# A change to a kernel

A Trainium2 kernel in raw Bass. Each change is traced through the code before it is run; then its result is given, and at the end why.

## The inputs

The reference program's inputs, by name, type and shape:

~~~text
x: float32 [128, 128, 384]
adj: float32 [128, 128, 128]
L0_gnn_wq: float32 [384, 384]
L0_gnn_bq: float32 [384]
L0_gnn_wk: float32 [384, 384]
L0_gnn_bk: float32 [384]
L0_gnn_wv: float32 [384, 384]
L0_gnn_bv: float32 [384]
L0_gnn_wo: float32 [384, 384]
L0_gnn_bo: float32 [384]
L0_gnn_w1: float32 [384, 1536]
L0_gnn_b1: float32 [1536]
L0_gnn_w2: float32 [1536, 384]
L0_gnn_b2: float32 [384]
L0_gnn_alpha1: float32 [384]
L0_gnn_gamma1: float32 [384]
L0_gnn_alpha2: float32 [384]
L0_gnn_gamma2: float32 [384]
~~~

## The kernel

This version passes the check below.

~~~python
from contextlib import ExitStack
import concourse.bass as bass
from concourse import mybir
F32 = mybir.dt.float32
F32R = mybir.dt.float32r
ALU = mybir.AluOpType
ACT = mybir.ActivationFunctionType
AX = mybir.AxisListType
P = 128
PAIR = 2
HEADS = 8
HALF = 64
TILE = 32
HI, LO = 0, 1
PASSES = ((LO, HI), (HI, LO), (HI, HI))
RMS_EPS = 1e-6
LN_EPS = 1e-5
STAGE_SLOTS = 6
EARLY_PLACES = 13
LAG_SCORES, LAG_ATTN, LAG_FF = 1, 2, 3
def build_layer(nc, x, adj, wq, bq, wk, bk, wv, bv, wo, bo, w1, b1, w2, b2,
                alpha1, gamma1, alpha2, gamma2, out):
    graphs, nodes, d = x.shape
    f = w1.shape[1]
    rest = d // HEADS - TILE
    groups = graphs // PAIR
    toks = PAIR * nodes
    dh = d // HEADS
    kd = d // P
    hp = HEADS // 2
    fc = f // P
    scale = float(dh) ** -0.5
    slots = groups + LAG_FF
    last = groups - 1
    assert nodes == P and kd * P == d and HEADS == 8 and 2 * rest == TILE and dh <= HALF
    ctx = ExitStack()
    with ctx:
        def sb(name, shape, dt=F32):
            return ctx.enter_context(nc.sbuf_tensor(name, shape, dt))
        def ps(name, cols):
            return ctx.enter_context(nc.psum_tensor(name, [P, cols], F32))
        def sem(name):
            return ctx.enter_context(nc.semaphore(name))
        def sems(name, n):
            return [sem(f"{name}{i}") for i in range(n)]
        ctx.enter_context(nc.allow_non_contiguous_dma(reason="biases laid out by partition, once"))
        wq_s = sb("wq_s", [P, 2, kd, d], F32R)
        wk_s = sb("wk_s", [P, 2, kd, d], F32R)
        wo_s = sb("wo_s", [P, 2, kd, d], F32R)
        w1_s = sb("w1_s", [P, 2, kd, f], F32R)
        w2_s = sb("w2_s", [P, 2, fc, d], F32R)
        stage = sb("stage", [P, STAGE_SLOTS, d])
        rows = sb("rows", [P, 7, d])
        BO, BV, B2, ALPHA1, GAMMA1, ALPHA2, GAMMA2 = range(7)
        ident = sb("ident", [P, P])
        x_in = sb("x_in", [P, PAIR, d])
        x_last = sb("x_last", [P, PAIR, d])
        bias = sb("bias", [P, PAIR, P])
        Q, K = 0, 1
        qk_flat = sb("qk_flat", [P, 2, kd, toks])
        qk = sb("qk", [P, 2, hp, toks])
        v_first = sb("v_first", [P, 2, PAIR, HEADS, TILE])
        v_rest = sb("v_rest", [P, 2, PAIR, HEADS, TILE])
        probs = sb("probs", [P, PAIR, HEADS, P])
        x1 = sb("x1", [P, 2, PAIR, d])
        h_raw = sb("h_raw", [P, 2, 2 * toks])
        y = sb("y", [P, PAIR, d])
        squares = sb("squares", [P, d])
        bq_col = sb("bq_col", [P, kd])
        bk_col = sb("bk_col", [P, kd])
        b1_col = sb("b1_col", [P, fc])
        neg_half = sb("neg_half", [P, 1])
        neg_max = sb("neg_max", [P, PAIR, HEADS])
        row_sum = sb("row_sum", [P, PAIR, HEADS])
        row_inv = sb("row_inv", [P, PAIR, HEADS])
        sb("gap_a", [P, 80])
        xT = sb("xT", [P, 2, kd, toks], F32R)
        x1T = sb("x1T", [P, 2, kd, toks], F32R)
        sb("gap_b", [P, 40])
        wv_s = sb("wv_s", [P, 2, kd, d], F32R)
        sb("gap_c", [P, 8])
        ctxT = sb("ctxT", [P, PAIR, 2, kd, P], F32R)
        h = sb("h", [P, 2, fc, toks], F32R)
        sum_sq1 = sb("sum_sq1", [P, PAIR])
        sum_sq2 = sb("sum_sq2", [P, PAIR])
        mean_sq1 = sb("mean_sq1", [P, PAIR])
        mean_sq2 = sb("mean_sq2", [P, PAIR])
        inv_rms1 = sb("inv_rms1", [P, PAIR])
        inv_rms2 = sb("inv_rms2", [P, PAIR])
        stats = sb("stats", [P, PAIR, 6])
        mean_var = sb("mean_var", [P, PAIR, 2])
        var_eps = sb("var_eps", [P, PAIR])
        inv_std = sb("inv_std", [P, PAIR])
        ps_att = [ps("ps_att0", HEADS * P), ps("ps_att1", HEADS * P)]
        ps_rows = [ps("ps_rows0", 512), ps("ps_rows1", 512)]
        ps_work = [ps("ps_work0", 512), ps("ps_work1", 512)]
        stage_loaded = sems("stage_loaded", STAGE_SLOTS + EARLY_PLACES)
        weight_hi = sem("weight_hi")
        weight_split = sem("weight_split")
        cols_loaded = sem("cols_loaded")
        bv_loaded = sem("bv_loaded")
        rows_loaded = sem("rows_loaded")
        pads_zeroed = sem("pads_zeroed")
        bq_scaled = sem("bq_scaled")
        ident_zeroed = sem("ident_zeroed")
        ident_ready = sem("ident_ready")
        x_in_loaded = sem("x_in_loaded")
        x_res_loaded = sem("x_res_loaded")
        x_last_loaded = sem("x_last_loaded")
        bias_loaded = sem("bias_loaded")
        y_stored = sem("y_stored")
        xT_done = sems("xT_done", 2)
        xT_hi = sems("xT_hi", 2)
        xT_lo = sems("xT_lo", 2)
        qk_done, qk_ready = sems("qk_done", 3), sems("qk_ready", 3)
        qk_moved = sem("qk_moved")
        v_done, v_ready = sems("v_done", PAIR), sems("v_ready", PAIR)
        scores_done = sems("scores_done", PAIR)
        scores_biased = sems("scores_biased", PAIR)
        max_ready = sems("max_ready", PAIR)
        exp_ready = sems("exp_ready", PAIR)
        inv_ready = sems("inv_ready", PAIR)
        probs_ready = sems("probs_ready", PAIR)
        probsT_done = sems("probsT_done", PAIR)
        probsT_ready = sems("probsT_ready", PAIR)
        ctx_done = sems("ctx_done", PAIR)
        ctx_hi = sems("ctx_hi", PAIR)
        ctx_lo = sems("ctx_lo", PAIR)
        attn_done = sems("attn_done", PAIR)
        x_res_biased = sem("x_res_biased")
        res1_ready = sems("res1_ready", PAIR)
        sq1_ready = sems("sq1_ready", PAIR)
        ms1_ready = sems("ms1_ready", PAIR)
        rms1_ready = sems("rms1_ready", PAIR)
        x1_scaled = sems("x1_scaled", PAIR)
        x1_ready = sems("x1_ready", PAIR)
        x1_b2_ready = sem("x1_b2_ready")
        x1T_done = sems("x1T_done", 2)
        x1T_hi = sems("x1T_hi", 2)
        x1T_lo = sems("x1T_lo", 2)
        up_done = sems("up_done", fc // 2)
        silu_ready = sems("silu_ready", fc // 2)
        h_hi = sems("h_hi", fc // 2)
        h_lo = sems("h_lo", fc // 2)
        down_done = sems("down_done", PAIR)
        x_last_biased = sem("x_last_biased")
        res2_ready = sems("res2_ready", PAIR)
        sq2_ready = sems("sq2_ready", PAIR)
        ms2_ready = sems("ms2_ready", PAIR)
        rms2_ready = sems("rms2_ready", PAIR)
        y_scaled = sems("y_scaled", PAIR)
        y_summed = sems("y_summed", PAIR)
        stats_ready = sems("stats_ready", PAIR)
        var_ready = sems("var_ready", PAIR)
        var_eps_ready = sems("var_eps_ready", PAIR)
        std_ready = sems("std_ready", PAIR)
        y_ready = sems("y_ready", PAIR)
        units = []
        places = STAGE_SLOTS + EARLY_PLACES
        loads_of_place = [0] * places
        def staged_at(n):
            return n if n < places else (n - places) % STAGE_SLOTS
        probs_words = probs[:].rearrange("p b h n -> p (b h n)")
        h_words = h_raw[:].rearrange("p a n -> p (a n)")
        early_places = [probs_words[:, i * d:(i + 1) * d] for i in range(5)] + [
            y[:, 0, :], y[:, 1, :], h_words[:, 0:d], h_words[:, d:2 * d],
            x1[:, 1, 0, :], x1[:, 1, 1, :], x_last[:, 0, :], x_last[:, 1, :]]
        def staging(n):
            i = staged_at(n)
            return stage[:, i, :] if i < STAGE_SLOTS else early_places[i - STAGE_SLOTS]
        def unit(loads, parts):
            i = staged_at(len(units))
            loads_of_place[i] += len(loads)
            units.append((loads, parts[HI], parts[LO], 16 * loads_of_place[i]))
        for w_dram, w_sb in ((wq, wq_s), (wk, wk_s), (wv, wv_s)):
            for kb in range(kd):
                unit([(0, P, w_dram[kb * P:(kb + 1) * P, :])], [w_sb[:, part, kb, :] for part in (HI, LO)])
        proj_units = len(units)
        wo_rows = wo.rearrange("(h e) n -> h e n", e=dh)
        for c in range(2):
            unit([(j * TILE, TILE, wo_rows[4 * c + j, 0:TILE, :]) for j in range(4)],
                 [wo_s[:, part, c, :] for part in (HI, LO)])
        unit([(j * rest, rest, wo_rows[j, TILE:dh, :]) for j in range(HEADS)],
             [wo_s[:, part, 2, :] for part in (HI, LO)])
        out_units = len(units)
        for kb in range(kd):
            for n in range(0, f, d):
                unit([(0, P, w1[kb * P:(kb + 1) * P, n:n + d])], [w1_s[:, part, kb, n:n + d] for part in (HI, LO)])
        up_units = len(units)
        for m in range(fc):
            unit([(0, P, w2[m * P:(m + 1) * P, :])], [w2_s[:, part, m, :] for part in (HI, LO)])
        wk_from = kd
        wv_from, wo_from, w1_from, w2_from = 2 * kd, proj_units, out_units, up_units
        loads_due = {(0, 1): range(wo_from, w1_from + 4), (1, 0): range(w1_from + 4, w2_from),
                     (2, 1): range(w2_from, w2_from + 6), (3, 1): range(w2_from + 6, len(units))}
        splits_due = {(0, "queries"): range(wk_from), (0, "keys"): range(wk_from, wv_from),
                      (0, "values"): range(wv_from, wo_from), (0, "end"): range(wo_from, w1_from),
                      (1, "softmax"): range(w1_from, w1_from + 4), (2, "softmax"): range(w1_from + 4, w2_from),
                      (3, "softmax"): range(w2_from, w2_from + 4),
                      (3, 0): range(w2_from + 4, w2_from + 5), (3, 1): range(w2_from + 5, w2_from + 6),
                      (3, 2): range(w2_from + 6, w2_from + 8), (3, 3): range(w2_from + 8, w2_from + 10),
                      (3, 4): range(w2_from + 10, len(units))}
        n_cols, n_rows = 3, 6
        moves = []
        for head in range(HEADS):
            at = 0
            while at < dh:
                c, p0 = divmod(head * dh + at, P)
                n = min(dh - at, P - p0)
                moves.append((p0, c, head % 2 * HALF + at, head // 2, n))
                at += n
        def place(head):
            return head % 2 * hp + head // 2
        def live(g):
            return 0 <= g < groups
        def through(g, each=1):
            return (g + 1) * each
        x_banks = (ps_work[1][:, 0:2 * toks], ps_work[0][:, 0:toks])
        x1_banks = (ps_att[0][:, 0:2 * toks], ps_att[0][:, 2 * toks:3 * toks])
        def run_slots(slot):
            for t in range(slots + 1):
                slot(t)
        def group_rows(ap, g):
            return ap[g * PAIR:(g + 1) * PAIR].rearrange("b n e -> n b e")
        block = ctx.enter_context(nc.Block())
        @block.sync
        def _(sp):
            def load_x(g):
                if live(g - 1 - LAG_ATTN):
                    for b in range(PAIR):
                        sp.wait_ge(res1_ready[b], through(g - 1 - LAG_ATTN))
                elif live(g - 1):
                    for i in range(2):
                        sp.wait_ge(xT_done[i], through(g - 1))
                sp.dma_start(x_in[:], group_rows(x, g)).then_inc(x_in_loaded, 16)
            def load_residual(g):
                if live(g + LAG_ATTN):
                    for i in range(2):
                        sp.wait_ge(xT_done[i], through(g + LAG_ATTN))
                else:
                    for b in range(PAIR):
                        sp.wait_ge(res1_ready[b], through(g - 1))
                sp.dma_start(x_in[:], group_rows(x, g)).then_inc(x_res_loaded, 16)
            def load_weights(n):
                i = staged_at(n)
                if n >= places + STAGE_SLOTS:
                    sp.wait_ge(weight_split, n - STAGE_SLOTS + 1)
                elif n >= places:
                    sp.wait_ge(weight_split, i + 1)
                for p0, rows_n, src in units[n][0]:
                    sp.dma_start(staging(n)[p0:p0 + rows_n, :], src).then_inc(stage_loaded[i], 16)
            load_x(0)
            for n in range(wk_from, wo_from):
                load_weights(n)
            sp.dma_start(rows[:, BV, :], bv.partition_broadcast(P)).then_inc(bv_loaded, 16)
            def slot_program(t):
                g_attn, g_ff, g_out = t - LAG_ATTN, t - LAG_FF, t - LAG_FF - 1
                if live(g_attn):
                    load_residual(g_attn)
                elif live(t + 1):
                    load_x(t + 1)
                if t == 1:
                    for i, row in ((BO, bo), (ALPHA1, alpha1), (GAMMA1, gamma1), (B2, b2), (ALPHA2, alpha2),
                                   (GAMMA2, gamma2)):
                        sp.dma_start(rows[:, i, :], row.partition_broadcast(P)).then_inc(rows_loaded, 16)
                for n in loads_due.get((t, 0), ()):
                    load_weights(n)
                if live(t):
                    if live(t - 1):
                        sp.wait_ge(scores_biased[PAIR - 1], through(t - 1))
                    sp.dma_start(bias[:], group_rows(adj, t)).then_inc(bias_loaded, 16)
                for n in loads_due.get((t, 1), ()) if t == 0 else ():
                    load_weights(n)
                if live(g_attn) and live(t + 1):
                    load_x(t + 1)
                if live(g_ff):
                    for b in range(PAIR):
                        if live(g_ff - 1):
                            sp.wait_ge(y_summed[b], through(g_ff - 1))
                    if t == LAG_FF:
                        sp.wait_ge(weight_split, places)
                    sp.dma_start(x_last[:], group_rows(x, g_ff)).then_inc(x_last_loaded, 16)
                if live(t):
                    if live(t - 1):
                        sp.wait_ge(scores_done[PAIR - 1], through(t - 1))
                    for i in range(3):
                        sp.wait_ge(qk_ready[i], through(t))
                    for p0, c, to, pair, n in moves if t > 0 else moves[:len(moves) // 2]:
                        sp.dma_start(qk[to:to + n, :, pair, :], qk_flat[p0:p0 + n, :, c, :]).then_inc(qk_moved, 16)
                if live(g_out) and g_out < last:
                    for b in range(PAIR):
                        sp.wait_ge(y_ready[b], through(g_out))
                    sp.dma_start(group_rows(out, g_out), y[:]).then_inc(y_stored, 16)
                elif live(g_out):
                    for b in range(PAIR):
                        sp.wait_ge(y_ready[b], through(g_out))
                        sp.dma_start(out[g_out * PAIR + b], y[:, b, :]).then_inc(y_stored, 16)
                for n in loads_due.get((t, 1), ()) if t > 0 else ():
                    load_weights(n)
            run_slots(slot_program)
            sp.wait_ge(y_stored, 16 * (groups - 1 + PAIR))
        @block.gpsimd
        def _(pool):
            pool.memset(v_rest[:], 0.0)
            pool.memset(neg_half[:], -0.5).then_inc(pads_zeroed, 1)
            pool.memset(ident[:], 0.0).then_inc(ident_zeroed, 1)
            pool.wait_ge(ident_zeroed, 1)
            pool.affine_select(out=ident[:], in_=ident[:], compare_op=ALU.not_equal, fill=1.0, base=0,
                               pattern=[[-1, P]], channel_multiplier=1).then_inc(ident_ready, 1)
            pool.wait_ge(rows_loaded, 16 * n_rows)
            pool.wait_ge(pads_zeroed, 1)
            def row(i):
                return rows[:, i, :].unsqueeze(1).to_broadcast([P, PAIR, d])
            def inverse_root(b, source, s_source, g, times, eps, shifted, s_shifted, result, s_result):
                pool.wait_ge(s_source[b], through(g))
                pool.tensor_scalar(shifted[:, b:b + 1], source, times, eps, ALU.mult,
                                   ALU.add).then_inc(s_shifted[b], 1)
                pool.wait_ge(s_shifted[b], through(g))
                pool.tensor_tensor(result[:, b:b + 1], shifted[:, b:b + 1], neg_half[:],
                                   ALU.pow).then_inc(s_result[b], 1)
            def rms1_root(g, b):
                inverse_root(b, sum_sq1[:, b:b + 1], sq1_ready, g, 1.0 / d, RMS_EPS,
                             mean_sq1, ms1_ready, inv_rms1, rms1_ready)
            def rms2_root(g, b):
                inverse_root(b, sum_sq2[:, b:b + 1], sq2_ready, g, 1.0 / d, RMS_EPS,
                             mean_sq2, ms2_ready, inv_rms2, rms2_ready)
            def std_root(g, b):
                inverse_root(b, mean_var[:, b, 1:2], var_ready, g, 1.0, LN_EPS,
                             var_eps, var_eps_ready, inv_std, std_ready)
            def slot_program(t):
                g_attn, g_ff, g_out = t - LAG_ATTN, t - LAG_FF, t - LAG_FF - 1
                if live(g_attn):
                    pool.wait_ge(x_res_loaded, through(g_attn, 16))
                    pool.tensor_tensor(x_in[:], x_in[:], row(BO), ALU.add).then_inc(x_res_biased, 1)
                if live(g_out):
                    rms2_root(g_out, 1)
                if live(g_attn):
                    for b in range(PAIR):
                        rms1_root(g_attn, b)
                if live(g_out):
                    std_root(g_out, 1)
                if live(g_ff):
                    pool.wait_ge(h_lo[fc // 2 - 1], through(g_ff))
                    for i in range(2):
                        pool.wait_ge(x1T_done[i], through(g_ff))
                    pool.tensor_tensor(x1[:, g_ff % 2], x1[:, g_ff % 2], row(B2),
                                       ALU.add).then_inc(x1_b2_ready, 1)
                    pool.wait_ge(x_last_loaded, through(g_ff, 16))
                    pool.tensor_tensor(x_last[:], x_last[:], row(GAMMA2),
                                       ALU.add).then_inc(x_last_biased, 1)
                    rms2_root(g_ff, 0)
                    std_root(g_ff, 0)
            run_slots(slot_program)
        @block.tensor
        def _(pe):
            def passes(ps_out, pairs):
                n = len(PASSES) * len(pairs)
                i = 0
                for stationary, moving in pairs:
                    for sta, mov in PASSES:
                        mm = pe.matmul(ps_out, stationary(sta), moving(mov), start=(i == 0), stop=(i == n - 1))
                        i += 1
                return mm
            def transpose_rows(ps_out, rows_in, blocks, done):
                for i, kb in enumerate(blocks):
                    for b in range(PAIR):
                        at = i * toks + b * P
                        mm = pe.transpose(ps_out[:, at:at + P], rows_in[:, b, kb * P:(kb + 1) * P], ident[:])
                mm.then_inc(done, 1)
            def transpose_x(g):
                pe.wait_ge(x_in_loaded, through(g, 16))
                for i, blocks in enumerate(((0, 1), (2,))):
                    if live(g - LAG_FF - 1):
                        pe.wait_ge(silu_ready[fc // 2 - 2 + i], through(g - LAG_FF - 1))
                    elif live(g - 1):
                        pe.wait_ge(v_ready[i], through(g - 1))
                    transpose_rows(x_banks[i], x_in, blocks, xT_done[i])
            def transpose_probs(g, b):
                pe.wait_ge(probs_ready[b], through(g, 2))
                if b == 0 and g == last:
                    for i in range(2):
                        pe.wait_ge(x1T_lo[i], through(g - 1))
                for head in range(HEADS):
                    mm = pe.transpose(ps_att[b][:, head * P:(head + 1) * P], probs[:, b, head, :], ident[:])
                mm.then_inc(probsT_done[b], 1)
            def transpose_x1(g):
                for b in range(PAIR):
                    pe.wait_ge(x1_ready[b], through(g))
                if g == last - 1:
                    pe.wait_ge(scores_biased[0], through(last))
                else:
                    pe.wait_ge(probsT_ready[0], through(min(g + 1, last)))
                for i, blocks in enumerate(((0, 1), (2,))):
                    transpose_rows(x1_banks[i], x1[:, g % 2], blocks, x1T_done[i])
            def context(g, b):
                pe.wait_ge(probsT_ready[b], through(g))
                pe.wait_ge(v_ready[b], through(g))
                if live(g + LAG_ATTN):
                    pe.wait_ge(xT_lo[1 - b], through(g + LAG_ATTN))
                else:
                    pe.wait_ge(silu_ready[fc // 2 - 1 - b], through(g + LAG_ATTN - LAG_FF - 1))
                for side in range(2):
                    for pair in range(hp):
                        head = 2 * pair + side
                        pe.matmul(ps_work[b][pair * TILE:(pair + 1) * TILE, 2 * P:3 * P], v_rest[:, g % 2, b, head, :],
                                  probs[:, b, place(head), :], start=(side == 0), stop=(side == 1))
                for head in range(HEADS):
                    p0, at = head % 4 * TILE, head // 4 * P
                    mm = pe.matmul(ps_work[b][p0:p0 + TILE, at:at + P], v_first[:, g % 2, b, head, :],
                                   probs[:, b, place(head), :], start=True, stop=True)
                mm.then_inc(ctx_done[b], 1)
            def scores(g, b):
                if b == 0:
                    pe.wait_ge(qk_moved, through(g, 16 * len(moves)))
                if live(g - 1):
                    pe.wait_ge(probsT_ready[b], through(g - 1))
                if b == 0 and live(g + LAG_SCORES - LAG_FF):
                    for i in range(2):
                        pe.wait_ge(x1T_lo[i], through(g + LAG_SCORES - LAG_FF))
                for head in range(HEADS):
                    c, p0 = head // 2, head % 2 * HALF
                    at = place(head) * P
                    mm = pe.matmul(ps_att[b][:, at:at + P],
                                   qk[p0:p0 + dh, Q, c, b * P:(b + 1) * P],
                                   qk[p0:p0 + dh, K, c, b * P:(b + 1) * P],
                                   start=True, stop=True)
                mm.then_inc(scores_done[b], 1)
            def output_product(g, b):
                if live(g + LAG_ATTN - LAG_FF - 1):
                    pe.wait_ge(res2_ready[b], through(g + LAG_ATTN - LAG_FF - 1))
                pe.wait_ge(ctx_lo[b], through(g))
                passes(ps_rows[b][:, 0:d], [
                    (lambda part, c=c: ctxT[:, b, part, c, :], lambda part, c=c: wo_s[:, part, c, :])
                    for c in range(kd)]).then_inc(attn_done[b], 1)
            def project_qk(g):
                for i in range(2):
                    pe.wait_ge(xT_lo[i], through(g))
                for n, blocks in enumerate((((wq_s, 0), (wq_s, 1)), ((wq_s, 2), (wk_s, 0)),
                                            ((wk_s, 1), (wk_s, 2)))):
                    if g == 0 and n < 2:
                        pe.wait_ge(weight_split, (n + 1) * kd)
                    if n == 2:
                        pe.wait_ge(qk_ready[0], through(g))
                    for j, (w, c) in enumerate(blocks):
                        mm = passes(ps_work[n % 2][:, j * toks:(j + 1) * toks], [
                            (lambda part, kb=kb: w[:, part, kb, c * P:(c + 1) * P],
                             lambda part, kb=kb: xT[:, part, kb, :]) for kb in range(kd)])
                    mm.then_inc(qk_done[n], 1)
            def project_v(g, b):
                if g == 0 and b == 0:
                    pe.wait_ge(weight_split, proj_units)
                pe.wait_ge(qk_ready[b + 1], through(g))
                passes(ps_work[1 - b][:, 0:d], [
                    (lambda part, kb=kb: xT[:, part, kb, b * P:(b + 1) * P],
                     lambda part, kb=kb: wv_s[:, part, kb, :]) for kb in range(kd)]).then_inc(v_done[b], 1)
            def up(g):
                for i in range(2):
                    pe.wait_ge(x1T_lo[i], through(g))
                for m in range(fc // 2):
                    if m >= 2:
                        pe.wait_ge(silu_ready[m - 2], through(g))
                    elif live(g + LAG_FF):
                        pe.wait_ge(v_ready[m], through(g + LAG_FF))
                    elif g == last:
                        pe.wait_ge(silu_ready[fc // 2 - 2 + m], through(g - 1))
                    for j in range(2):
                        mm = passes(ps_work[(m + 1) % 2][:, j * toks:(j + 1) * toks], [
                            (lambda part, kb=kb: w1_s[:, part, kb, (2 * m + j) * P:(2 * m + j + 1) * P],
                             lambda part, kb=kb: x1T[:, part, kb, :]) for kb in range(kd)])
                    mm.then_inc(up_done[m], 1)
            def down(g, b):
                if live(g + LAG_FF - LAG_ATTN):
                    pe.wait_ge(res1_ready[b], through(g + LAG_FF - LAG_ATTN))
                elif live(g - 1):
                    pe.wait_ge(res2_ready[b], through(g - 1))
                for m in range(fc):
                    if b == 0 and m % 2 == 0:
                        pe.wait_ge(h_lo[m // 2], through(g))
                    if b == 0 and g == 0:
                        pe.wait_ge(weight_split, up_units + m + 1)
                    for i, (sta, mov) in enumerate(PASSES):
                        mm = pe.matmul(ps_rows[b][:, 0:d], h[:, sta, m, b * P:(b + 1) * P], w2_s[:, mov, m, :],
                                       start=(m == 0 and i == 0), stop=(m == fc - 1 and i == len(PASSES) - 1))
                mm.then_inc(down_done[b], 1)
            def slot_program(t):
                g_scores, g_attn, g_ff = t - LAG_SCORES, t - LAG_ATTN, t - LAG_FF
                if t == 0:
                    transpose_x(0)
                if g_attn == last:
                    for b in range(PAIR):
                        transpose_probs(last, b)
                if live(g_attn):
                    for b in range(PAIR):
                        context(g_attn, b)
                if live(g_scores):
                    for b in range(PAIR):
                        scores(g_scores, b)
                if live(g_attn):
                    if g_attn == 0:
                        pe.wait_ge(weight_split, out_units)
                    for b in range(PAIR):
                        output_product(g_attn, b)
                if live(t):
                    project_qk(t)
                    for b in range(PAIR):
                        project_v(t, b)
                if live(g_ff):
                    if g_ff == 0:
                        pe.wait_ge(weight_split, up_units)
                    up(g_ff)
                elif live(t + 1):
                    transpose_x(t + 1)
                if live(g_scores) and g_scores < last:
                    for b in range(PAIR):
                        transpose_probs(g_scores, b)
                if live(g_ff) and live(t + 1):
                    transpose_x(t + 1)
                if live(g_attn):
                    transpose_x1(g_attn)
                if live(g_ff):
                    for b in range(PAIR):
                        down(g_ff, b)
            pe.wait_ge(ident_ready, 1)
            pe.wait_ge(pads_zeroed, 1)
            run_slots(slot_program)
        @block.scalar
        def _(act):
            def weights_hi(t, point):
                for n in splits_due.get((t, point), ()):
                    _, hi, _, loaded = units[n]
                    act.wait_ge(stage_loaded[staged_at(n)], loaded)
                    act.activation(hi, staging(n), ACT.Copy).then_inc(weight_hi, 1)
            for n in range(wk_from):
                act.dma_start(staging(n), units[n][0][0][2]).then_inc(stage_loaded[staged_at(n)], 16)
            for col, src in ((bq_col, bq), (bk_col, bk), (b1_col, b1)):
                act.dma_start(col[:], src.rearrange("(c p) -> p c", p=P)).then_inc(cols_loaded, 16)
            def transposed_hi(g, i, ps_in, done, xT_out, ready):
                blocks = 2 - i
                act.wait_ge(done[i], through(g))
                act.activation(xT_out[:, HI, 2 * i:2 * i + blocks, :].rearrange("p c n -> p (c n)"),
                               ps_in[:, 0:blocks * toks], ACT.Copy).then_inc(ready[i], 1)
            def probsT_out(g, b):
                act.wait_ge(probsT_done[b], through(g))
                act.activation(probs[:, b].rearrange("p h n -> p (h n)"), ps_att[b][:],
                               ACT.Copy).then_inc(probsT_ready[b], 1)
            def context_hi(g, b):
                act.wait_ge(ctx_done[b], through(g))
                act.activation(ctxT[:, b, HI].rearrange("p c n -> p (c n)"), ps_work[b][:, 0:d],
                               ACT.Copy).then_inc(ctx_hi[b], 1)
            def exponentials(g, b):
                act.wait_ge(max_ready[b], through(g))
                for head in range(HEADS):
                    e = act.activation(probs[:, b, head, :], probs[:, b, head, :], ACT.Exp,
                                       bias=neg_max[:, b, head:head + 1], accum_out=row_sum[:, b, head:head + 1])
                    if head % hp == hp - 1:
                        e.then_inc(exp_ready[b], 1)
            def squares_after(done, g):
                if live(g):
                    act.wait_ge(done, through(g))
            def attention_squares(g, b):
                act.wait_ge(res1_ready[b], through(g))
                if b == 1:
                    squares_after(sq1_ready[0], g)
                elif live(g + LAG_ATTN - LAG_FF - 1):
                    squares_after(sq2_ready[1], g + LAG_ATTN - LAG_FF - 1)
                else:
                    squares_after(sq1_ready[1], g - 1)
                act.activation(squares[:], x1[:, g % 2, b, :], ACT.Square,
                               accum_out=sum_sq1[:, b:b + 1]).then_inc(sq1_ready[b], 1)
            def output_squares(g, b):
                act.wait_ge(res2_ready[b], through(g))
                if b == 1:
                    squares_after(sq2_ready[0], g)
                elif live(g + LAG_FF - LAG_ATTN):
                    squares_after(sq1_ready[1], g + LAG_FF - LAG_ATTN)
                else:
                    squares_after(sq2_ready[1], g - 1)
                act.activation(squares[:], y[:, b, :], ACT.Square,
                               accum_out=sum_sq2[:, b:b + 1]).then_inc(sq2_ready[b], 1)
            def queries_out(g, n):
                act.wait_ge(qk_done[n], through(g))
                if n == 0 and live(g - 1):
                    act.wait_ge(qk_moved, through(g - 1, 16 * len(moves)))
                for j, c in enumerate(((0, 1), (2,))[n]):
                    e = act.activation(qk_flat[:, Q, c, :], ps_work[n][:, j * toks:(j + 1) * toks], ACT.Identity,
                                       bias=bq_col[:, c:c + 1], scale=scale)
                if n == 1:
                    e = act.activation(qk_flat[:, K, 0, :], ps_work[1][:, toks:2 * toks], ACT.Identity,
                                       bias=bk_col[:, 0:1])
                e.then_inc(qk_ready[n], 1)
            def silu(g):
                for m in range(fc // 2):
                    act.wait_ge(up_done[m], through(g))
                    if m >= 2:
                        act.wait_ge(h_lo[m - 2], through(g))
                    elif live(g - 1):
                        act.wait_ge(h_lo[fc // 2 - 2 + m], through(g - 1))
                    for j in range(2):
                        e = act.activation(h_raw[:, m % 2, j * toks:(j + 1) * toks],
                                           ps_work[(m + 1) % 2][:, j * toks:(j + 1) * toks], ACT.Silu,
                                           bias=b1_col[:, 2 * m + j:2 * m + j + 1])
                    e.then_inc(silu_ready[m], 1)
                    weights_hi(g + LAG_FF, m)
            def slot_program(t):
                g_scores, g_attn, g_ff, g_out = t - LAG_SCORES, t - LAG_ATTN, t - LAG_FF, t - LAG_FF - 1
                def x_out():
                    for i in range(2):
                        transposed_hi(t + 1, i, x_banks[i], xT_done, xT, xT_hi)
                if t == 0:
                    weights_hi(t, "queries")
                    for i in range(2):
                        transposed_hi(0, i, x_banks[i], xT_done, xT, xT_hi)
                    weights_hi(t, "keys")
                    weights_hi(t, "values")
                if g_attn == last:
                    for b in range(PAIR):
                        probsT_out(last, b)
                if live(g_out):
                    output_squares(g_out, 1)
                if live(g_attn):
                    for b in range(PAIR):
                        context_hi(g_attn, b)
                weights_hi(t, "softmax")
                if t == 0:
                    act.wait_ge(cols_loaded, 16 * n_cols)
                    act.wait_ge(bq_scaled, 1)
                if t <= 1:
                    queries_out(t, 0)
                if live(g_scores):
                    exponentials(g_scores, 0)
                if live(g_attn):
                    attention_squares(g_attn, 0)
                if live(t) and t > 1:
                    queries_out(t, 0)
                if live(g_attn):
                    attention_squares(g_attn, 1)
                if live(t):
                    queries_out(t, 1)
                if live(g_scores) and g_scores < last:
                    exponentials(g_scores, 1)
                if t == 0:
                    for i in range(3):
                        act.wait_ge(qk_ready[i], through(t))
                    for p0, c, to, pair, n in moves[len(moves) // 2:]:
                        act.dma_start(qk[to:to + n, :, pair, :], qk_flat[p0:p0 + n, :, c, :]).then_inc(qk_moved, 16)
                if live(g_ff):
                    act.preload_act_table(ACT.Silu)
                    if g_ff == 0:
                        act.wait_ge(weight_split, places)
                    silu(g_ff)
                elif live(t + 1):
                    x_out()
                weights_hi(t, "end")
                if live(g_scores) and g_scores < last:
                    for b in range(PAIR):
                        probsT_out(g_scores, b)
                if live(g_ff) and live(t + 1):
                    x_out()
                if live(g_attn):
                    for i in range(2):
                        transposed_hi(g_attn, i, x1_banks[i], x1T_done, x1T, x1T_hi)
                if live(g_ff):
                    if live(g_scores + 1) or g_scores == last:
                        act.preload_act_table(ACT.Exp)
                    if g_scores == last:
                        exponentials(last, 1)
                    output_squares(g_ff, 0)
            run_slots(slot_program)
        @block.vector
        def _(dve):
            dve.wait_ge(pads_zeroed, 1)
            def scale_query_bias():
                dve.wait_ge(cols_loaded, 16 * n_cols)
                dve.tensor_scalar(bq_col[:], bq_col[:], scale, None, ALU.mult).then_inc(bq_scaled, 1)
            def weights_lo(t, point):
                for n in splits_due.get((t, point), ()):
                    _, hi, lo, _ = units[n]
                    dve.wait_ge(weight_hi, n + 1)
                    dve.tensor_tensor(lo, staging(n), hi.bitcast(F32),
                                      ALU.subtract).then_inc(weight_split, 1)
            def transposed_lo(g, i, ps_in, hi_ready, xT_out, ready):
                blocks = 2 - i
                dve.wait_ge(hi_ready[i], through(g))
                part = [xT_out[:, p, 2 * i:2 * i + blocks, :].rearrange("p c n -> p (c n)") for p in (HI, LO)]
                dve.tensor_tensor(part[LO], ps_in[:, 0:blocks * toks], part[HI].bitcast(F32),
                                  ALU.subtract).then_inc(ready[i], 1)
            def context_lo(g, b):
                dve.wait_ge(ctx_hi[b], through(g))
                dve.tensor_tensor(ctxT[:, b, LO].rearrange("p c n -> p (c n)"), ps_work[b][:, 0:d],
                                  ctxT[:, b, HI].rearrange("p c n -> p (c n)").bitcast(F32),
                                  ALU.subtract).then_inc(ctx_lo[b], 1)
            def bias_and_max(g, b):
                dve.wait_ge(scores_done[b], through(g))
                if b == 0:
                    dve.wait_ge(bias_loaded, through(g, 16))
                dve.tensor_tensor(probs[:, b], ps_att[b][:].rearrange("p (h n) -> p h n", n=P),
                                  bias[:, b, :].unsqueeze(1).to_broadcast([P, HEADS, P]),
                                  ALU.add).then_inc(scores_biased[b], 1)
                dve.wait_ge(scores_biased[b], through(g))
                dve.tensor_reduce(neg_max[:, b, :], probs[:, b], AX.X, ALU.max,
                                  negate=True).then_inc(max_ready[b], 1)
            def normalise(g, b, half):
                heads = slice(half * hp, (half + 1) * hp)
                dve.wait_ge(exp_ready[b], through(g, 2) - 1 + half)
                dve.reciprocal(row_inv[:, b, heads], row_sum[:, b, heads]).then_inc(inv_ready[b], 1)
                dve.wait_ge(inv_ready[b], through(g, 2) - 1 + half)
                dve.tensor_tensor(probs[:, b, heads], probs[:, b, heads],
                                  row_inv[:, b, heads].unsqueeze(2).to_broadcast([P, hp, P]),
                                  ALU.mult).then_inc(probs_ready[b], 1)
            def keys_out(g):
                dve.wait_ge(qk_done[2], through(g))
                if live(g - 1):
                    dve.wait_ge(qk_moved, through(g - 1, 16 * len(moves)))
                for c in (1, 2):
                    e = dve.tensor_scalar(qk_flat[:, K, c, :], ps_work[0][:, (c - 1) * toks:c * toks],
                                          bk_col[:, c:c + 1], None, ALU.add)
                e.then_inc(qk_ready[2], 1)
            def values_out(g, b):
                if g == 0 and b == 0:
                    dve.wait_ge(bv_loaded, 16)
                dve.wait_ge(v_done[b], through(g))
                if live(g - 2):
                    dve.wait_ge(ctx_done[b], through(g - 2))
                by_head = ps_work[1 - b][:, 0:d].rearrange("p (h e) -> p h e", e=dh)
                bias_by_head = rows[:, BV, :].rearrange("p (h e) -> p h e", e=dh)
                dve.tensor_tensor(v_first[:, g % 2, b], by_head[:, :, 0:TILE], bias_by_head[:, :, 0:TILE], ALU.add)
                for side in range(2):
                    e = dve.tensor_tensor(
                        v_rest[:, g % 2, b, side:HEADS:2, side * rest:(side + 1) * rest],
                        by_head[:, side:HEADS:2, TILE:dh], bias_by_head[:, side:HEADS:2, TILE:dh], ALU.add)
                e.then_inc(v_ready[b], 1)
            def residual1(g, b):
                if b == 0:
                    dve.wait_ge(x_res_biased, through(g))
                dve.wait_ge(attn_done[b], through(g))
                dve.tensor_tensor(x1[:, g % 2, b, :], ps_rows[b][:, 0:d], x_in[:, b, :],
                                  ALU.add).then_inc(res1_ready[b], 1)
            def norm1(g, b):
                dve.wait_ge(rms1_ready[b], through(g))
                dve.scalar_tensor_tensor(out=x1[:, g % 2, b, :], in0=x1[:, g % 2, b, :],
                                         scalar=inv_rms1[:, b:b + 1], in1=rows[:, ALPHA1, :],
                                         op0=ALU.mult, op1=ALU.mult).then_inc(x1_scaled[b], 1)
                dve.wait_ge(x1_scaled[b], through(g))
                dve.tensor_tensor(x1[:, g % 2, b, :], x1[:, g % 2, b, :], rows[:, GAMMA1, :],
                                  ALU.add).then_inc(x1_ready[b], 1)
            def split_h(g, m):
                hi = h[:, HI, 2 * m:2 * m + 2, :].rearrange("p c n -> p (c n)")
                dve.wait_ge(silu_ready[m], through(g))
                dve.tensor_copy(hi, h_raw[:, m % 2, :]).then_inc(h_hi[m], 1)
                dve.wait_ge(h_hi[m], through(g))
                dve.tensor_tensor(h[:, LO, 2 * m:2 * m + 2, :].rearrange("p c n -> p (c n)"), h_raw[:, m % 2, :],
                                  hi.bitcast(F32), ALU.subtract).then_inc(h_lo[m], 1)
            def residual2(g, b):
                if b == 0:
                    dve.wait_ge(x1_b2_ready, through(g))
                    if live(g - 1):
                        dve.wait_ge(y_stored, through(g - 1, 16))
                dve.wait_ge(down_done[b], through(g))
                dve.tensor_tensor(y[:, b, :], ps_rows[b][:, 0:d], x1[:, g % 2, b, :],
                                  ALU.add).then_inc(res2_ready[b], 1)
            def norm2_and_stats(g, b):
                dve.wait_ge(rms2_ready[b], through(g))
                dve.scalar_tensor_tensor(out=y[:, b, :], in0=y[:, b, :], scalar=inv_rms2[:, b:b + 1],
                                         in1=rows[:, ALPHA2, :], op0=ALU.mult,
                                         op1=ALU.mult).then_inc(y_scaled[b], 1)
                dve.wait_ge(y_scaled[b], through(g))
                if b == 0:
                    dve.wait_ge(x_last_biased, through(g))
                dve.tensor_tensor(y[:, b, :], y[:, b, :], x_last[:, b, :], ALU.add).then_inc(y_summed[b], 1)
                dve.wait_ge(y_summed[b], through(g))
                dve.bn_stats(stats[:, b, :], y[:, b, :]).then_inc(stats_ready[b], 1)
                dve.wait_ge(stats_ready[b], through(g))
                dve.bn_aggr(mean_var[:, b, :], stats[:, b, :]).then_inc(var_ready[b], 1)
            def layer_norm(g, b):
                dve.wait_ge(std_ready[b], through(g))
                dve.tensor_scalar(y[:, b, :], y[:, b, :], mean_var[:, b, 0:1], inv_std[:, b:b + 1],
                                  ALU.subtract, ALU.mult).then_inc(y_ready[b], 1)
            def slot_program(t):
                g_scores, g_attn, g_ff, g_out = t - LAG_SCORES, t - LAG_ATTN, t - LAG_FF, t - LAG_FF - 1
                if live(g_out):
                    residual2(g_out, 1)
                if t == 0:
                    weights_lo(t, "queries")
                    for i in range(2):
                        transposed_lo(0, i, x_banks[i], xT_hi, xT, xT_lo)
                    weights_lo(t, "keys")
                    scale_query_bias()
                    weights_lo(t, "values")
                if live(g_attn):
                    for b in range(PAIR):
                        context_lo(g_attn, b)
                    if g_attn == 0:
                        dve.wait_ge(rows_loaded, 16 * n_rows)
                if live(g_scores):
                    bias_and_max(g_scores, 0)
                if live(g_attn):
                    residual1(g_attn, 0)
                if live(g_scores):
                    bias_and_max(g_scores, 1)
                if live(g_attn):
                    residual1(g_attn, 1)
                weights_lo(t, "softmax")
                if live(g_out):
                    if g_out < last:
                        layer_norm(g_out, 0)
                    norm2_and_stats(g_out, 1)
                if live(g_attn):
                    norm1(g_attn, 0)
                if live(t):
                    keys_out(t)
                if live(g_scores):
                    normalise(g_scores, 0, 0)
                if live(t):
                    values_out(t, 0)
                if live(g_scores):
                    normalise(g_scores, 0, 1)
                if live(t):
                    values_out(t, 1)
                if live(g_out):
                    layer_norm(g_out, 1)
                if live(g_attn):
                    norm1(g_attn, 1)
                if live(g_scores) and g_scores < last:
                    for half in range(2):
                        normalise(g_scores, 1, half)
                if live(g_ff):
                    for m in range(fc // 2):
                        split_h(g_ff, m)
                        weights_lo(t, m)
                if live(t + 1):
                    for i in range(2):
                        transposed_lo(t + 1, i, x_banks[i], xT_hi, xT, xT_lo)
                weights_lo(t, "end")
                if live(g_attn):
                    for i in range(2):
                        transposed_lo(g_attn, i, x1_banks[i], x1T_hi, x1T, x1T_lo)
                if g_scores == last:
                    for half in range(2):
                        normalise(last, 1, half)
                if live(g_ff):
                    residual2(g_ff, 0)
                    norm2_and_stats(g_ff, 0)
                    if g_ff == last:
                        layer_norm(g_ff, 0)
            run_slots(slot_program)
_INS = ["x", "adj"] + ["L0_gnn_" + n for n in (
    "wq", "bq", "wk", "bk", "wv", "bv", "wo", "bo", "w1", "b1", "w2", "b2",
    "alpha1", "gamma1", "alpha2", "gamma2")]
def kernel(**inputs):
    import numpy as _np
    import concourse.bacc as _bacc
    from concourse import mybir as _mybir
    from concourse.bass_utils import run_bass_kernel_spmd as _run
    nc = _bacc.Bacc("TRN2", target_bir_lowering=False, num_devices=1, dynamic_dma_scratch_size=1024)
    arrays, args = {}, []
    for name in _INS:
        a = _np.ascontiguousarray(inputs[name])
        arrays[f"in_{name}"] = a
        args.append(nc.dram_tensor(f"in_{name}", a.shape, _mybir.dt.from_np(a.dtype), kind="ExternalInput").ap())
    args.append(nc.dram_tensor("out", inputs["x"].shape, F32, kind="ExternalOutput").ap())
    build_layer(nc, *args)
    r = _run(nc, [arrays], core_ids=[0])
    return r.results[0]["out"]
~~~

## The check

Each version is built for the chip and then run in the instruction-level simulator with its race detector on. The run must end, and the outputs must be finite and agree with the reference within bounds. A version can fail by a data race, a semaphore race, a deadlock, NaN or inf, wrong values, a read of memory that it has not written, or a refusal by the build. The simulator fills memory that was never written with NaN and refuses most reads of bytes that still belong to an earlier tile. The race detector takes semaphore waits and drains, with what follows from them, as order. Queue order serves between TensorE's matmuls and transposes, except in the row-tile case below; on another engine it does not order a compute instruction's write after an earlier compute instruction's read, whatever the distance. It also counts as data races, when nothing orders them, two engines on one PSUM bank and 32-partition quadrant, reads included; two matmuls from different row tiles of one tiling mode into one bank and quadrant; and two Pool instructions in which different Q7 cores both read or both write the same 16 partitions, the cores being counted from each operand's start partition. A wait on an engine's compute instruction covers its earlier compute instructions. Most reads of SBUF or PSUM bytes last written under another tensor's name are refused, padding included.

## Change 1, to the kernel above

~~~diff
--- before.py
+++ after.py
@@ -361,6 +361,8 @@
                         mm = pe.matmul(ps_out, stationary(sta), moving(mov), start=(i == 0), stop=(i == n - 1))
                         i += 1
                 return mm
+            def short_product(ps_out):
+                pe.matmul(ps_out, wo_s[:, HI, 0, 0:8], wo_s[:, HI, 0, 0:8], start=True, stop=True)
             def transpose_rows(ps_out, rows_in, blocks, done):
                 for i, kb in enumerate(blocks):
                     for b in range(PAIR):
@@ -428,6 +430,8 @@
             def output_product(g, b):
                 if live(g + LAG_ATTN - LAG_FF - 1):
                     pe.wait_ge(res2_ready[b], through(g + LAG_ATTN - LAG_FF - 1))
+                if b == 0:
+                    short_product(ps_rows[0][0:8, 384:392])
                 pe.wait_ge(ctx_lo[b], through(g))
                 passes(ps_rows[b][:, 0:d], [
                     (lambda part, c=c: ctxT[:, b, part, c, :], lambda part, c=c: wo_s[:, part, c, :])
@@ -473,6 +477,8 @@
                     pe.wait_ge(res1_ready[b], through(g + LAG_FF - LAG_ATTN))
                 elif live(g - 1):
                     pe.wait_ge(res2_ready[b], through(g - 1))
+                if b == 0:
+                    short_product(ps_rows[0][0:8, 384:392])
                 for m in range(fc):
                     if b == 0 and m % 2 == 0:
                         pe.wait_ge(h_lo[m // 2], through(g))
~~~

### Trace

1. Hunks in order.
- Hunk 1 adds `short_product`: one TensorE matmul, both operands `wo_s[:, HI, 0, 0:8]` (F32R, 128 × 8), `start=True, stop=True`, no increment.
- Hunk 2 calls it in `output_product` for `b == 0`, before `pe.wait_ge(ctx_lo[b], ...)`, into `ps_rows[0][0:8, 384:392]`.
- Hunk 3 makes the same call in `down` for `b == 0`, before the `m` loop.

2. Shapes. `2 * rest == TILE` gives rest = 16, dh = 48, d = 384, kd = 3. `ps_rows[0]` has 512 fp32 columns, 2 KiB, one bank. Columns 384:392 lie inside it, beyond the `0:d` of the existing users. Partitions 0:8 are quadrant 0. No memory is added.

3. Legality. K = 128, M = 8, N = 8, the output starts at PSUM partition 0, byte 1536, aligned, fp32. Both operands are SBUF F32R, starting at partition 0. The Trainium skill, "PSUM — Partial Sum Buffer", mentions float32r matmuls only as forcing the full column group, with the clearing still following the quadrants written. On a minimum M or N for float32r the Trainium skill does not say; the builder's checks are not printed, so this stays a residual risk and the verdict does not rest on it.

4. Is `wo_s[:, HI, 0, 0:8]` written before the first read? Units 0–8 are wq, wk, wv, so `proj_units` = 9. Unit 9 (c = 0) loads four strips of 32 rows, filling all 128 partitions, and ScalarE copies them to `wo_s[:, HI, 0, :]` at `(0, "end")`. `out_units` = 12. The first `short_product` is in slot t = 2, g_attn = 0, behind `pe.wait_ge(weight_split, out_units)`. VectorE raises `weight_split` to 10 on unit 9 only after `dve.wait_ge(weight_hi, n + 1)`. The bytes are therefore written under the name `wo_s`, and never rewritten.

5. Bank sharing. The same page states that two engines on one bank and quadrant collide even at disjoint columns. The other-engine users of `ps_rows[0]` are two VectorE reads: `residual1(g, 0)`, which increments `res1_ready[0]`, and `residual2(g, 0)`, which increments `res2_ready[0]`. ScalarE never touches `ps_rows`. Each new write must follow the previous read and precede the next.

6. Hunk 2, earlier reads. Slot t runs `output_product(t-2, 0)`.
- t = 2, g = 0: nothing has touched the bank.
- t = 3, g = 1: `live(g + LAG_ATTN - LAG_FF - 1)` is live(-1), false, so no local wait. The last read is `residual1(0, 0)` from slot 2, and the new matmul stands ahead of the `ctx_lo` wait. Is it unordered? In slot 2 TensorE ran `transpose_x1(0)` with `pe.wait_ge(x1_ready[b], through(g))`. `x1_ready[0]` comes from `norm1(0, 0)`, a later VectorE instruction than `residual1(0, 0)`, and a wait on an engine's compute instruction covers its earlier compute instructions. That wait orders the write.
- t = 4, g = 2: waits `res2_ready[0] >= through(0)` = 1, from `residual2(0, 0)` at the end of VectorE's slot 3. That also covers `residual1(1, 0)`, earlier in slot 3.
- Middle t: waits `through(t-4)`, matching `residual2(t-4, 0)` of slot t-1.
- Last, g = last, t = last+2: waits for `residual2(last-2, 0)` of slot last+1, the latest read issued.

7. Hunk 3, earlier reads. Slot t runs `down(t-3, 0)`.
- t = 3, g = 0: waits `res1_ready[0] >= through(1)` = 2, the `residual1(1, 0)` of slot 3. No `residual2` precedes it.
- Middle: waits on `residual1(g+1, 0)` of the same slot, later on VectorE than `residual2(g-1, 0)` of the slot before.
- Last, g = last: live(last+1) is false, so `pe.wait_ge(res2_ready[b], through(g - 1))` applies. That read ends slot last+2, after `residual1(last, 0)`.
In every trip the call sits below the wait.

8. Later reads. `residual1(g, 0)` waits on `attn_done[0]` and `residual2(g, 0)` on `down_done[0]`, both attached to matmuls issued after the short one. The Trainium skill, "TensorE: Matmul & The Clock Gate", states that matmuls start and end in program order. The short write is finished before either read begins.

9. TensorE neighbours. The next writes to the bank are K = 128 matmuls, all rows like the short one, so no two row tiles meet and queue order serves. The preceding matmuls, `scores` into `ps_att[1]` or transposes into `ps_att`/`ps_work`, target other banks.

10. Written-bits. `start=True` clears the bits of bank `ps_rows[0]`, quadrant 0. Is a group open there? The previous group ended in an earlier `output_product` or `down`. The next opens with `start=(i == 0)` or `start=(m == 0 and i == 0)` and overwrites columns 0:384. No partial sum is lost. Columns 384:392 are never read, and hold finite products.

11. Semaphores. No wait or increment is added, moved or removed, so all counts stand and no cycle can form.

12. Weighing. No fault was found. The riskiest access is the short write at t = 3 in `output_product(1, 0)`, which has no local wait; `pe.wait_ge(x1_ready[b], through(g))` in `transpose_x1(0)` closes it. What remains is a possible build rule on an 8 × 8 float32r matmul. The version should pass.

Verdict before the run: it passes the check (chance of passing: 85 in 100).

### Result

The version passed the check. It also gave the right result on a Trainium2 chip.

## Why change 1 passed

A near version failed with a data race:

~~~text
PsumBankConflict: PSUM bank conflict (core 0): PE WRITE(ps_rows1) and the earlier DVE READ(ps_rows1) both use PSUM bank 5, partitions 0-31, and nothing orders them: the earlier instruction is DVE instruction #153 and engine PE is only synchronized with DVE instructions through #148.
Prior Instruction I-34505 : DVE TensorTensor wait:S[down_done1]>=1 out=[dt.float32@y_set+384:[[768, 128], [1, 384]]] in=[dt.float32@ps_rows1_set:[[512, 128], [1, 384]], dt.float32@x1_set+384:[[1536, 128], [1, 384]]] op=AluOpType.add  update:S[res2_ready1]++1
[cut]
~~~

From that version to this one:

~~~diff
--- before.py
+++ after.py
@@ -432,5 +432,5 @@
                     pe.wait_ge(res2_ready[b], through(g + LAG_ATTN - LAG_FF - 1))
                 if b == 0:
-                    short_product(ps_rows[1][0:8, 384:392])
+                    short_product(ps_rows[0][0:8, 384:392])
                 pe.wait_ge(ctx_lo[b], through(g))
                 passes(ps_rows[b][:, 0:d], [
@@ -479,5 +479,5 @@
                     pe.wait_ge(res2_ready[b], through(g - 1))
                 if b == 0:
-                    short_product(ps_rows[1][0:8, 384:392])
+                    short_product(ps_rows[0][0:8, 384:392])
                 for m in range(fc):
                     if b == 0 and m % 2 == 0:
~~~

Each short matmul writes columns 384:392, partitions 0:8, of a bank that VectorE also reads. The deciding rule, from the check and from the Trainium skill, "PSUM — Partial Sum Buffer": two engines on one bank and quadrant collide even at disjoint columns, so the write must follow the last VectorE read of that bank.

The call stands under `if b == 0`, so the wait above it is `pe.wait_ge(res2_ready[b], ...)` or `pe.wait_ge(res1_ready[b], ...)` with b = 0: the reads of `ps_rows[0]`, the bank now written. The thinnest trip is `output_product(1, 0)` at t = 3, with no local wait; `pe.wait_ge(x1_ready[b], through(g))` in `transpose_x1(0)` covers `residual1(0, 0)`.

The near version wrote `ps_rows[1]` under the same b = 0 waits. Its message names I-34505, which waits on `down_done1>=1`, reads `ps_rows1` and raises `res2_ready1`: that is `residual2(0, 1)`, first in VectorE's slot 4. The TensorE instruction is cut; the first TensorE write to `ps_rows[1]` after `down(0, 1)`, on which that read waits, is the call in `output_product(2, 0)` at t = 4, whose wait `res2_ready[0] >= 1` reaches only `residual2(0, 0)` of slot 3. The `ctx_lo[0]` wait, which would cover that read, comes after the call. The regular write to `ps_rows[1]` is protected by its own wait on `res2_ready[1]`. The near version on a chip: not run.

The trace in hindsight. Steps 5 to 7 decided it, by matching each call to a wait covering the last VectorE read of `ps_rows[0]`; step 6 closed the trip at t = 3, which lacks a local wait, through `x1_ready[0]`. The list in step 9 is incomplete: at t = last+2 the matmuls before the call in `output_product` are those of `context`, and at t = last+3 those before the call in `down` are those of `up`. Both write `ps_work`, so the conclusion about other banks stands. Step 2 inferred d = 384 from the assert; the 384-element rows in the message confirm it. Step 3 left the legality of an 8 × 8 float32r matmul open, because the builder's checks are not printed; the build accepted it, and the chip run gave the right result.

To carry over. When a matmul is added into unused columns of a PSUM bank that VectorE or ScalarE reads, check on every trip that a wait before it covers the last read of that same bank and quadrant. Inside code indexed by `b`, compare the bank index written with the index of the semaphore waited on.
